# A change to a kernel

A Trainium2 kernel in Tile. Each change is traced through the code before it is run; then its result is given, and at the end why.

## The inputs

From the reference program:

~~~python
kernel_name = 'mk_adj_preln_d2_adj_128_641b36'
def setup_inputs(seed: int = 0):
    np.random.seed(seed)
    _w = jnp.asarray
    def _rec_inputs():
        import jax
        import jax.numpy as jnp
        _gk = jax.random.key(seed)
        x = -0.003407 + 1.001 * jax.random.normal(jax.random.fold_in(_gk, 1), (3327, 128), jnp.float32)
        _a = jax.random.bernoulli(jax.random.fold_in(_gk, 2), 0.00961827, (3327, 3327))
        _a = jnp.logical_or(_a, jnp.swapaxes(_a, -1, -2))
        _a = jnp.logical_or(_a, jnp.eye(3327, dtype=bool))
        _af = _a.astype(jnp.float32)
        _af = _af * jax.random.uniform(jax.random.fold_in(_gk, 3), (3327, 3327), jnp.float32, 0.05, 1)
        adj = _af
        return x, adj
    x, adj = _rec_inputs()
    def _L0_gnn_setup():
        import jax, jax.numpy as jnp
        import numpy as np
        N = 1024
        IN_DIM = 128
        OUT_DIM = 128
        HEADS = 4
        def _gatv2_head(x, A_shape, w1, w2, a, Wlin):
            x1 = x @ w1
            x2 = x @ w2
            E = jax.nn.leaky_relu(x1[:, None, :] + x2[None, :, :], negative_slope=0.01)
            s = E @ a
            s = jnp.tanh(s / 8.0) * 8.0
            s = jnp.exp(s) * A_shape
            s = s / jnp.sum(s, axis=-1, keepdims=True)
            out = s @ x @ Wlin.T
            return jax.nn.leaky_relu(out, negative_slope=0.01)
        key = jax.random.key(seed)
        ks = jax.random.split(key, 7)
        x = jax.random.normal(ks[0], (N, IN_DIM), dtype=jnp.float32)
        A_shape = jax.random.uniform(ks[1], (N, N), dtype=jnp.float32)
        w1 = jax.random.normal(ks[2], (HEADS, IN_DIM, OUT_DIM), dtype=jnp.float32)
        w2 = jax.random.normal(ks[3], (HEADS, IN_DIM, OUT_DIM), dtype=jnp.float32)
        a = jax.random.normal(ks[4], (HEADS, OUT_DIM), dtype=jnp.float32)
        Wlin = jax.random.normal(ks[5], (HEADS, OUT_DIM, IN_DIM), dtype=jnp.float32) * (1.0 / np.sqrt(IN_DIM))
        w = jax.random.normal(ks[6], (OUT_DIM * HEADS, OUT_DIM), dtype=jnp.float32)
        return {'x': x, 'A_shape': A_shape, 'w1': w1, 'w2': w2, 'a': a, 'Wlin': Wlin, 'w': w}
    _L0_gnn_all = _L0_gnn_setup()
    _L0_gnn_in = {k: v for k, v in _L0_gnn_all.items() if k in ('w1', 'w2', 'a', 'Wlin', 'w', )}
    del _L0_gnn_all
    def _L1_gnn_setup():
        import jax, jax.numpy as jnp
        import numpy as np
        N = 8192
        IN_DIM = 128
        OUT_DIM = 128
        EDGE_P = 0.002
        key = jax.random.key(seed)
        k1, k2, k3, k4 = jax.random.split(key, 4)
        H = jax.random.normal(k1, (N, IN_DIM), dtype=jnp.float32)
        A = (jax.random.uniform(k2, (N, N)) < EDGE_P).astype(jnp.float32)
        limit = np.sqrt(6.0 / (IN_DIM + OUT_DIM)).astype(np.float32)
        W = jax.random.uniform(k3, (OUT_DIM, IN_DIM), minval=-limit, maxval=limit, dtype=jnp.float32)
        bound = 1.0 / np.sqrt(IN_DIM)
        b = jax.random.uniform(k4, (OUT_DIM,), minval=-bound, maxval=bound, dtype=jnp.float32)
        return {'H': H, 'A': A, 'W': W, 'b': b}
    _L1_gnn_all = _L1_gnn_setup()
    _L1_gnn_in = {k: v for k, v in _L1_gnn_all.items() if k in ('W', 'b', )}
    del _L1_gnn_all
    return {
        "x": x,
        "adj": adj,
        "L0_gnn_w1": _L0_gnn_in["w1"],
        "L0_gnn_w2": _L0_gnn_in["w2"],
        "L0_gnn_a": _L0_gnn_in["a"],
        "L0_gnn_Wlin": _L0_gnn_in["Wlin"],
        "L0_gnn_w": _L0_gnn_in["w"],
        "L1_gnn_W": _L1_gnn_in["W"],
        "L1_gnn_b": _L1_gnn_in["b"],
    }
~~~

## The kernel

This version passes the check below. Parts that the changes do not touch are left out, as marked.

~~~python
from contextlib import ExitStack
import concourse.bass as bass
import concourse.tile as tile
from concourse import mybir
from concourse.bass import ds
from concourse.masks import make_identity
from concourse._compat import with_exitstack
F32 = mybir.dt.float32
AF = mybir.ActivationFunctionType
OP = mybir.AluOpType
AX = mybir.AxisListType
PSUM = bass.MemoryType.PSUM
P = 128
SLOPE = 0.01
CAP = 8.0
EPS = 1e-5
BANK = 512
def _inv_sqrt(nc, pool, out, v):
    shape = list(v.shape)
    root = pool.tile(shape, F32, name="is_root")
    nc.scalar.activation(root, v, AF.Sqrt)
    r = pool.tile(shape, F32, name="is_r")
    nc.vector.reciprocal(r, root)
    q = pool.tile(shape, F32, name="is_q")
    nc.vector.tensor_mul(q, r, r)
    nc.vector.tensor_mul(q, q, v)
    nc.vector.tensor_scalar(q, q, -0.5, 1.5, op0=OP.mult, op1=OP.add)
    nc.vector.tensor_mul(out, r, q)
def _norm_relu(nc, pool, out, x):
    _, nb, d = x.shape
    big = [P, nb, d]
    tot = pool.tile([P, nb], F32, name="ln_tot")
    nc.vector.tensor_reduce(tot, x, AX.X, OP.add)
    mean = pool.tile([P, nb], F32, name="ln_mean")
    nc.vector.tensor_scalar(mean, tot, 1.0 / d, None, op0=OP.mult)
    nc.vector.tensor_sub(out, x, mean[:, :, None].to_broadcast(big))
    sq = pool.tile(big, F32, name="ln_sq")
    nc.scalar.activation(sq, out, AF.Square)
    sqs = pool.tile([P, nb], F32, name="ln_sqs")
    nc.vector.tensor_reduce(sqs, sq, AX.X, OP.add)
    var = pool.tile([P, nb], F32, name="ln_var")
    nc.vector.tensor_scalar(var, sqs, 1.0 / d, EPS, op0=OP.mult, op1=OP.add)
    rstd = pool.tile([P, nb], F32, name="ln_rstd")
    _inv_sqrt(nc, pool, rstd, var)
    nc.vector.scalar_tensor_tensor(out, out, 0.0, rstd[:, :, None].to_broadcast(big), op0=OP.max, op1=OP.mult)
SLOTS = 32
EXTRA = 40
HALF = 64
OVT = 3
ROW = 198
FEAT = 64
WORK = 133
def _dense_layer0(tc, nc, x, adj, w1, w2, a, wlin, w, x_sb, ident):
    NP, D = x.shape
    H = w1.shape[0]
    NB = NP // P
    BIG = [P, NB, D]
    parts, at = [], 0
# ... lines 59 to 62 left out
    x_v = x.rearrange("(b p) d -> p b d", p=P)
    for lo in range(0, NB, 13):
        hi = min(NB, lo + 13)
        nc.sync.dma_start(x_sb[:, lo:hi, :], x_v[:, lo:hi, :])
    with ExitStack() as l0:
        res = l0.enter_context(tc.tile_pool(name="d_res", bufs=1))
        h_sb = res.tile(BIG, F32, name="d_h")
        hT = res.tile([P, NP], F32, name="d_hT")
        x2T = res.tile([P, H, NP], F32, name="d_x2T")
        w1_sb = res.tile([P, H, D], F32, name="d_w1")
        wlinT = res.tile([P, H, D], F32, name="d_wlinT")
        w_sb = res.tile([P, H, D], F32, name="d_w")
        aT = res.tile([P, H], F32, name="d_aT")
        lin = res.tile([P, H, P], F32, name="d_lin")
        sel = res.tile([P, H, 63], F32, name="d_sel")
        nc.scalar.dma_start(w1_sb, w1.rearrange("h k d -> k h d"))
        nc.scalar.dma_start(w_sb, w.rearrange("(h k) d -> k h d", k=P))
        with tc.tile_pool(name="d_pre", bufs=1) as pre, tc.tile_pool(
            name="d_pre_ps", bufs=4, space=PSUM
        ) as pre_ps:
            w2_sb = pre.tile([P, H, D], F32, name="d_w2")
            nc.scalar.dma_start(w2_sb, w2.rearrange("h k d -> k h d"))
            wlin_sb = pre.tile([P, H, D], F32, name="d_wlin")
            nc.scalar.dma_start(wlin_sb, wlin.rearrange("h o d -> o h d"))
            a_sb = pre.tile([H, D], F32, name="d_a")
            nc.scalar.dma_start(a_sb, a)
            pt = pre_ps.tile([P, H, P], F32, name="d_pre_t")
# ... lines 90 to 92 left out
            pt = pre_ps.tile([P, H, P], F32, name="d_pre_t")
# ... lines 94 to 99 left out
            for b0 in range(0, NB, 4):
                n = min(4, NB - b0)
                pt = pre_ps.tile([P, 4, P], F32, name="d_pre_t")
# ... lines 103 to 105 left out
                for h in range(H):
                    px = pre_ps.tile([P, BANK], F32, name="d_pre_x")
                    nc.tensor.matmul(px[:, :n * P], w2_sb[:, h, :], hT[:, b0 * P:(b0 + n) * P], start=True, stop=True)
                    nc.scalar.copy(x2T[:, h, b0 * P:(b0 + n) * P], px[:, :n * P])
        blk = l0.enter_context(tc.tile_pool(name="d_blk", bufs=1))
        rpool = l0.enter_context(tc.tile_pool(name="d_rpool", bufs=4))
        spool = l0.enter_context(tc.tile_pool(name="d_spool", bufs=2))
        tpool = l0.enter_context(tc.tile_pool(name="d_tpool", bufs=2))
        ps_sc = l0.enter_context(tc.tile_pool(name="d_ps_sc", bufs=2, space=PSUM))
        ps_tr = l0.enter_context(tc.tile_pool(name="d_ps_tr", bufs=1, space=PSUM))
        ps_acc = l0.enter_context(tc.tile_pool(name="d_ps_acc", bufs=1, space=PSUM))
        x_flat = x_sb.rearrange("p b d -> p (b d)")
        with tc.For_i(0, NB, 1) as ib:
            adjb = blk.tile([P, NP], F32, name="d_adjb")
            nc.sync.dma_start(adjb, adj[ds(ib * P, P), :])
            hTb = blk.tile([P, P], F32, name="d_hTb")
            nc.vector.tensor_copy(hTb, hT[:, ds(ib * P, P)])
            pu = ps_tr.tile([P, H, P], F32, name="d_tr")
            for h in range(H):
                nc.tensor.matmul(pu[:, h, :], w1_sb[:, h, :], hTb, start=True, stop=True)
            x1T = blk.tile([P, H, P], F32, name="d_x1T")
            nc.vector.tensor_copy(x1T, pu)
            pp = ps_acc.tile([P, P], F32, name="d_acc")
            for h in range(H):
                nc.tensor.matmul(pp[:, h:h + 1], x1T[:, h, :], aT[:, h:h + 1], start=True, stop=True)
            bias = blk.tile([P, H], F32, name="d_bias")
            nc.vector.tensor_scalar(bias, pp[:, :H], SLOPE / CAP, None, op0=OP.mult)
            outT = blk.tile([P, H, P], F32, name="d_outT")
            for h in range(H):
                s = spool.tile([P, NP], F32, name="d_s")
                for c0, width in parts:
                    chunks = [(o, min(BANK, width - o)) for o in range(0, width, BANK)]
                    ps = ps_sc.tile([P, 3, BANK], F32, name="d_ps")
                    for c, (o, n) in enumerate(chunks):
                        nc.tensor.matmul(ps[:, c, :n], lin[:, h, :], x2T[:, h, c0 + o:c0 + o + n], start=True, stop=False)
                    for m in range(32):
                        rs = []
                        for g in range(4):
                            r = rpool.tile([P, 3 * BANK - 256], F32, name="d_r")
# ... lines 145 to 164 left out
                tot = tpool.tile([P, 1], F32, name="d_tot")
                nc.vector.scalar_tensor_tensor(s, s, 1.0, adjb, op0=OP.mult, op1=OP.mult, accum_out=tot)
                inv = tpool.tile([P, 1], F32, name="d_inv")
                nc.vector.reciprocal(inv, tot)
                pa = ps_acc.tile([P, P], F32, name="d_acc")
                for j0 in range(0, NB, 4):
                    n = min(4, NB - j0)
                    pt = ps_tr.tile([P, 4, P], F32, name="d_tr")
                    for k in range(n):
                        nc.tensor.transpose(pt[:, k, :], s[:, (j0 + k) * P:(j0 + k + 1) * P], ident)
                    sT = tpool.tile([P, 4, P], F32, name="d_sT")
# ... lines 176 to 178 left out
                aggT = tpool.tile([P, P], F32, name="d_aggT")
                nc.vector.tensor_copy(aggT, pa)
                po = ps_tr.tile([P, 4, P], F32, name="d_tr")
                nc.tensor.matmul(po[:, 0, :], aggT, wlinT[:, h, :], start=True, stop=True)
                o1 = tpool.tile([P, P], F32, name="d_o1")
                nc.vector.tensor_scalar(o1, po[:, 0, :], inv, None, op0=OP.mult)
                o2 = tpool.tile([P, P], F32, name="d_o2")
                nc.vector.scalar_tensor_tensor(o2, o1, SLOPE, o1, op0=OP.mult, op1=OP.max)
                pq = ps_tr.tile([P, 4, P], F32, name="d_tr")
                nc.tensor.transpose(pq[:, 0, :], o2, ident)
                nc.vector.tensor_copy(outT[:, h, :], pq[:, 0, :])
            py = ps_acc.tile([P, P], F32, name="d_acc")
            for h in range(H):
                nc.tensor.matmul(py, outT[:, h, :], w_sb[:, h, :], start=(h == 0), stop=(h == H - 1))
            nc.vector.tensor_add(x_flat[:, ds(ib * P, P)], x_flat[:, ds(ib * P, P)], py)
def _sparse_layer0(tc, nc, x, adj, w1, w2, a, wlin, w, x_sb, deg, flag, ident):
    NP, D = x.shape
    H = w1.shape[0]
    NB = NP // P
    BIG = [P, NB, D]
    SEG = NP // 64
    NT = 32
    NG = 9
    NTAB = 2
    with ExitStack() as l0:
        res = l0.enter_context(tc.tile_pool(name="res", bufs=1))
        dram = l0.enter_context(tc.tile_pool(name="dram", bufs=1, space=bass.MemoryType.DRAM))
        tables = [dram.tile([2 * (NP + 1), ROW], F32, name=f"table{k}") for k in range(NTAB)]
        hT_d = dram.tile([P, NP], F32, name="hT_d")
        w1_sb = res.tile([P, H, D], F32, name="w1_sb")
        w2_sb = res.tile([P, H, D], F32, name="w2_sb")
        wlinT = res.tile([P, H, D], F32, name="wlinT")
        w_sb = res.tile([P, H, D], F32, name="w_sb")
        sel = res.tile([P, H, 63], F32, name="sel")
        p_all = res.tile([P, NB, 2 * H], F32, name="p_all")
        code = res.tile([P, NP], mybir.dt.uint16, name="code")
        iota_e = res.tile([P, 2 * OVT * P], F32, name="iota_e")
        epos = res.tile([P, 2 * OVT], F32, name="epos")
        tmask = res.tile([P, 16], F32, name="tmask")
        modsel = res.tile([P, P], F32, name="modsel")
        qmask = res.tile([P, 8], F32, name="qmask")
        hoff = res.tile([P, 2], F32, name="hoff")
        ones = res.tile([P, P], F32, name="ones")
        lower = res.tile([P, P], F32, name="lower")
        rowid = res.tile([P, 1], F32, name="rowid")
# ... lines 224 to 241 left out
        pa = l0.enter_context(tc.tile_pool(name="pa", bufs=1))
        pb = l0.enter_context(tc.tile_pool(name="pb", bufs=2))
        pat = l0.enter_context(tc.tile_pool(name="pat", bufs=2))
        ph = l0.enter_context(tc.tile_pool(name="ph", bufs=2))
        pr = l0.enter_context(tc.tile_pool(name="pr", bufs=2))
        pv = l0.enter_context(tc.tile_pool(name="pv", bufs=1))
        ps_tr = l0.enter_context(tc.tile_pool(name="ps_tr", bufs=2, space=PSUM))
        ps_z = l0.enter_context(tc.tile_pool(name="ps_z", bufs=3, space=PSUM))
        ps_s = l0.enter_context(tc.tile_pool(name="ps_s", bufs=1, space=PSUM))
        ps_m = l0.enter_context(tc.tile_pool(name="ps_m", bufs=1, space=PSUM))
        ps_a = l0.enter_context(tc.tile_pool(name="ps_a", bufs=1, space=PSUM))
        class Blk:
            pass
        def load(b):
            blks[b].adjb = pa.tile([P, NP], F32, name="adjb")
            nc.sync.dma_start(blks[b].adjb, adj[b * P:(b + 1) * P, :])
        def prep(b, k):
            adjb = blks[b].adjb
            hTb = pb.tile([P, P], F32, name="hTb")
            nc.sync.dma_start(hTb, hT_d[:, b * P:(b + 1) * P])
            csum = pb.tile([P, 4], F32, name="csum")
            nc.scalar.activation(adjb, adjb, AF.Copy, accum_out=deg[:, b:b + 1])
            yield
            tab = tables[b % NTAB]
            k.tab = tab
            tab_v = [tab[t0:t0 + NP, :HALF].rearrange("(b p) c -> p b c", p=P) for t0 in (0, NP + 1)]
            def tables_step(j0):
                n = min(4, NB - j0)
                pt = ps_tr.tile([P, 4, P], F32, name="tr")
                for q in range(n):
                    nc.tensor.transpose(pt[:, q, :], adjb[:, (j0 + q) * P:(j0 + q + 1) * P], ident)
                at = pat.tile([P, 4, P], F32, name="at")
                nc.scalar.copy(at[:, :n, :], pt[:, :n, :])
                for hb in range(2):
                    nc.sync.dma_start(tab_v[hb][:, j0:j0 + n, :], at[:, :n, HALF * hb:HALF * hb + HALF])
            cand = pb.tile([P, 2, 256], F32, name="cand", bufs=1)
            tab_at = 0
            codes = None
            part = NP // 4
            for sgm in range(64):
                if sgm % 32 == 0:
                    codes = pa.tile([P, 2, part], mybir.dt.uint16, name="codes")
                    for i in range(2):
                        c0 = (sgm // 16 + i) * part
                        nc.vector.scalar_tensor_tensor(codes[:, i], adjb[:, c0:c0 + part], 0.0, code[:, c0:c0 + part],
                                                       op0=OP.not_equal, op1=OP.mult, accum_out=csum[:, sgm // 16 + i:sgm // 16 + i + 1])
                        yield
                nc.vector.max(cand[:, sgm // 32, 8 * (sgm % 32):8 * (sgm % 32) + 8],
                              codes.rearrange("p a b -> p (a b)")[:, sgm % 32 * SEG:(sgm % 32 + 1) * SEG])
                if sgm % 8 == 7:
                    yield
                if sgm % 8 == 3 and tab_at < NB:
                    tables_step(tab_at)
                    tab_at += 4
            while tab_at < NB:
                tables_step(tab_at)
                tab_at += 4
# ... lines 299 to 301 left out
            lists = pb.tile([P, 64 + 48], F32, name="lists")
            k.lists = lists
            for c in range(2):
                for r in range(SLOTS // 8):
                    top = lists[:, SLOTS * c + 8 * r:SLOTS * c + 8 * r + 8]
                    nc.vector.max(top, cand[:, c, :])
                    nc.vector.match_replace(out=cand[:, c, :], in_to_replace=top, in_values=cand[:, c, :], imm_value=0.0)
                    yield
            lq = pb.tile([P, 4, 8, 16], F32, name="lq", bufs=1)
            nc.vector.tensor_tensor(lq, modsel.rearrange("p (q s) -> p q s", q=8)[:, None].to_broadcast([P, 4, 8, 16]),
                                    lists[:, :64].rearrange("p (c s) -> p c s", c=4)[:, :, None, :].to_broadcast([P, 4, 8, 16]), OP.mult)
            yield
            yield
            pm = ps_m.tile([P, BANK], F32, name="pm")
            for c in range(4):
                nc.tensor.matmul(pm[:, 16 * c:16 * c + 16], lq[:, c].rearrange("p q s -> p (q s)"), tmask, start=True, stop=True)
            idx = pb.tile([P, 2, 4, 8], mybir.dt.int32, name="idx")
# ... lines 319 to 332 left out
            some = pb.tile([P, EXTRA], F32, name="some")
            cnt = pb.tile([P, 1], F32, name="cnt")
# ... lines 335 to 340 left out
            pm = ps_m.tile([P, BANK], F32, name="pm")
            nc.tensor.matmul(pm[:, :1], lower, cnt, start=True, stop=True)
            nc.vector.tensor_add(ext[:, 40:41], pm[:, :1], hoff[:, :1])
            end = pb.tile([P, 1], F32, name="end")
            nc.vector.tensor_add(end, cnt, ext[:, 40:41])
            yield
            lsum = pb.tile([P, 1], F32, name="lsum")
            nc.vector.tensor_reduce(lsum, lists[:, :64 + EXTRA], AX.X, OP.add)
            miss = pb.tile([P, 1], F32, name="miss")
# ... lines 350 to 355 left out
            oi = pb.tile([P, 2 * OVT * P], F32, name="oi")
# ... lines 357 to 362 left out
            pm = ps_m.tile([P, BANK], F32, name="pm")
# ... lines 364 to 366 left out
            ex = pb.tile([P, 2 * OVT, 48], F32, name="ex")
            nc.scalar.copy(ex, ex_ps)
            yield
            rel = pb.tile([P, 2 * OVT], F32, name="rel")
            nc.vector.tensor_sub(rel, epos, ex[:, :, 40])
            big = [P, 2 * OVT, EXTRA]
            hit = pb.tile(big, F32, name="lq", bufs=1)
# ... lines 374 to 376 left out
            hits = pb.tile([P, 2 * OVT], F32, name="hits")
            nc.vector.tensor_reduce(hits, hit, AX.X, OP.add)
            idxo = pb.tile([P, 2, OVT], mybir.dt.int32, name="idxo")
# ... lines 380 to 385 left out
            pm = ps_m.tile([P, BANK], F32, name="pm")
            nc.tensor.matmul(pm, hTb, w1_sb.rearrange("p h d -> p (h d)"), start=True, stop=True)
            x1b = pb.tile([P, H * D], F32, name="x1b")
            nc.scalar.copy(x1b, pm)
            yield
            pm = ps_m.tile([P, BANK], F32, name="pm")
            for h in range(H):
                nc.tensor.matmul(pm[:, h * P:(h + 1) * P], w1_sb[:, h, :], hTb, start=True, stop=True)
            x1n = pb.tile([P, H, P], F32, name="x1n")
            nc.scalar.activation(x1n, pm[:, :H * P].rearrange("p (h i) -> p h i", h=H), AF.Copy, scale=-1.0)
            pmx = pb.tile([P, 16, H], F32, name="pmx")
# ... lines 397 to 400 left out
            pm = ps_m.tile([P, BANK], F32, name="pm")
            nc.tensor.matmul(pm[:, :16 * H], modsel, pmx.rearrange("p t h -> p (t h)"), start=True, stop=True)
            pex = pb.tile([P, 16, H], F32, name="pex")
# ... lines 404 to 406 left out
        def gather(k, hb):
            g = pg.tile([P, NT + OVT, ROW], F32, name="g")
            for t in range(NT + OVT):
                at = k.idx[:, hb, t // 8, t % 8:t % 8 + 1] if t < NT else k.idxo[:, hb, t - NT:t - NT + 1]
                nc.gpsimd.indirect_dma_start(
                    out=g[:, t, :], out_offset=None, in_=k.tab[:, :],
                    in_offset=bass.IndirectOffsetOnAxis(ap=at, axis=0))
            k.g[hb] = g
        def stage_t(k, hb, m):
            nk = 4 if m < 8 else OVT
            g = k.g[hb]
            pt = ps_tr.tile([P, 4, P], F32, name="tr")
            for q in range(nk):
                nc.tensor.transpose(pt[:, q, :], g[:, m * 4 + q, FEAT:FEAT + D], ident)
            hte = ph.tile([P, 4, P], F32, name="hte")
            nc.scalar.copy(hte[:, :nk, :], pt[:, :nk, :])
            return hte
        def stage_z(k, hb, m, hte, slot):
# ... lines 425 to 427 left out
            for h in range(H):
                z = ps_z.tile([P, BANK], F32, name="z")
                r = pr.tile([P, BANK], F32, name=f"r{h}")
# ... lines 431 to 442 left out
        def stage_r(k, hb, m, rs):
            n = 4 * P if m < 8 else OVT * P
            if m == 0:
                k.s = ps_s.tile([P, BANK], F32, name="s")
            for h in range(H):
                nc.tensor.matmul(k.s[32 * h:32 * h + 32, :n], sel[:, h, 31 - m:63 - m], rs[h][:, :n],
                                 start=(m == 0), stop=(m == 8))
        def finish(b, k, hb):
            g = k.g[hb]
            ssb = ph.tile([P, BANK], F32, name="ssb", bufs=1)
# ... lines 453 to 455 left out
            pt = ps_tr.tile([P, 4, P], F32, name="tr")
            for q in range(4):
                nc.tensor.transpose(pt[:, q, :], ssb[:, q * P:(q + 1) * P], ident)
            sc = pb.tile([P, NT + OVT, H], F32, name="sc")
# ... lines 460 to 468 left out
            th = pb.tile([P, NT + OVT, H], F32, name="th")
            nc.scalar.activation(th, sc, AF.Tanh, scale=1.0 / CAP)
            pe = pb.tile([P, NT + OVT, H], F32, name="pe")
            nc.scalar.activation(pe, th, AF.Exp, scale=CAP)
            yield
            wq = pb.tile([P, NT, 8], F32, name="wq", bufs=1)
# ... lines 475 to 478 left out
            wt = pv.tile([P, NT, H, 8], F32, name="wt", bufs=2)
# ... lines 480 to 483 left out
            am = pb.tile([P, OVT, HALF], F32, name="am", bufs=1)
            wo = pv.tile([P, OVT, 8, H, 8], F32, name="wo")
# ... lines 486 to 491 left out
            ag = ps_a.tile([P, 2, 256], F32, name="ag")
# ... lines 493 to 503 left out
            rec = pv.tile([P, 2], F32, name="rec")
            nc.vector.reciprocal(rec, ag[:, :, WORK - 1])
            agn = pv.tile([P, 2, D], F32, name="agn")
# ... lines 507 to 509 left out
            pt = ps_tr.tile([P, 4, P], F32, name="tr")
            for u in range(2):
                nc.tensor.transpose(pt[:, u, :], agn[:, u, :], ident)
            if hb == 0:
                k.agT = pv.tile([P, 16, H, 8], F32, name="agT")
# ... lines 515 to 519 left out
            po = ps_tr.tile([P, 4, P], F32, name="tr")
            for h in range(H):
                nc.tensor.matmul(po[:, h, :].rearrange("p (t q) -> p t q", q=8), wlinT[:, h, :], k.agT[:, :, h, :],
                                 start=True, stop=True)
            outT = pv.tile([P, H, P], F32, name="outT")
            nc.scalar.copy(outT, po)
            yield
            nc.vector.scalar_tensor_tensor(outT, outT, SLOPE, outT, op0=OP.mult, op1=OP.max)
            yield
            yield
            py = ps_tr.tile([P, 4, P], F32, name="tr")
            for h in range(H):
                nc.tensor.matmul(py[:, 0, :], outT[:, h, :], w_sb[:, h, :], start=(h == 0), stop=(h == H - 1))
            nc.vector.tensor_add(x_sb[:, b, :], x_sb[:, b, :], py[:, 0, :])
            yield
        blks = []
        for b in range(NB):
            k = Blk()
            k.g, k.ready = {}, False
            blks.append(k)
        NPREP = 58
        SLOTP = 6 * 2 * NG
        AHEAD = 0.5
        preps = [prep(b, blks[b]) for b in range(NB)]
        done = [0] * NB
        state = {"slot": 0, "fetched": 0, "limit": 3}
        ends = []
        def advance(upto):
            for b in range(NB):
                while done[b] < NPREP and b * NPREP + done[b] < upto:
                    if next(preps[b], "end") == "end":
                        done[b] = NPREP
                    else:
                        done[b] += 1
                        assert done[b] < NPREP
        def fetch():
            while state["fetched"] < min(state["limit"], 2 * NB) and blks[state["fetched"] // 2].ready:
                gather(blks[state["fetched"] // 2], state["fetched"] % 2)
                state["fetched"] += 1
        def allow():
            state["limit"] += 1
        def slot():
            state["slot"] += 1
            t = state["slot"] / SLOTP
            while ends and next(ends[0], "end") == "end":
                ends.pop(0)
            advance(NPREP * (1 + t + min(1.0, t) * AHEAD))
            fetch()
        groups = [(b, hb, m) for b in range(NB) for hb in range(2) for m in range(NG)]
        with tc.tile_pool(name="pre", bufs=1) as pre:
            load(0)
            rq3 = pre.tile([P, 8, 16], F32, name="rq3")
            nc.gpsimd.affine_select(rq3, ones[:, :1].to_broadcast([P, 8, 16]), [[-1, 8], [-8, 16]], OP.is_equal, 0.0,
                                    base=0, channel_multiplier=1)
            rq = pre.tile([P, 8], F32, name="rq")
            nc.vector.tensor_reduce(rq, rq3, AX.X, OP.add)
            nc.vector.tensor_copy(modsel.rearrange("p (q s) -> p q s", q=8), rq[:, :, None].to_broadcast([P, 8, 16]))
            wlin_sb = pre.tile([P, H, D], F32, name="wlin_sb")
            nc.scalar.dma_start(wlin_sb, wlin.rearrange("h o d -> o h d"))
            a_sb = pre.tile([H, D], F32, name="a_sb")
            nc.scalar.dma_start(a_sb, a)
            a_bc = pre.tile([P, H, D], F32, name="a_bc")
            nc.scalar.dma_start(a_bc, a[None, :, :].to_broadcast([P, H, D]))
            aT = pre.tile([P, H], F32, name="aT")
            pt = ps_z.tile([P, BANK], F32, name="z").rearrange("p (h i) -> p h i", h=H)
            for h in range(H):
                nc.tensor.transpose(pt[:, h, :], wlin_sb[:, h, :], ident)
            nc.vector.tensor_copy(wlinT, pt)
            pt = ps_z.tile([P, BANK], F32, name="z").rearrange("p (h i) -> p h i", h=H)
            nc.tensor.transpose(pt[:, 1, :H], a_sb, ident[:H, :H])
            nc.vector.tensor_copy(aT, pt[:, 1, :H])
            nc.vector.memset(sel, 0.0)
            nc.vector.tensor_scalar(sel[:, :, 31], aT, 1.0 - SLOPE, None, op0=OP.mult)
            wa = pre.tile([P, 3 * H], F32, name="wa")
            prod = pre.tile([P, H, D], F32, name="prod")
            nc.vector.tensor_mul(prod, w2_sb, a_bc)
            nc.vector.tensor_reduce(wa[:, :H], prod, AX.X, OP.add)
            nc.vector.tensor_mul(prod, w1_sb, a_bc)
            nc.vector.tensor_reduce(wa[:, H:2 * H], prod, AX.X, OP.add)
            nc.vector.tensor_scalar(wa[:, 2 * H:], wa[:, H:2 * H], SLOPE, None, op0=OP.mult)
            nc.vector.tensor_scalar(wa[:, :H], wa[:, :H], SLOPE, None, op0=OP.mult)
            hq = pre.tile([P, NB, ROW - FEAT], F32, name="hq")
            nc.vector.memset(hq[:, :, P:], 1.0)
            cen = pre.tile(BIG, F32, name="cen")
            tot = pre.tile([P, NB], F32, name="tot")
# ... lines 605 to 607 left out
            sq = pre.tile(BIG, F32, name="sq")
            nc.scalar.activation(sq, cen, AF.Square)
            var = pre.tile([P, NB], F32, name="var")
            nc.vector.tensor_reduce(var, sq, AX.X, OP.add)
            nc.vector.tensor_scalar(var, var, 1.0 / D, EPS, op0=OP.mult, op1=OP.add)
            rstd = pre.tile([P, NB], F32, name="rstd")
            _inv_sqrt(nc, pre, rstd, var)
            hT = pre.tile([P, NP], F32, name="hT")
            zero = pre.tile([1, ROW], F32, name="zero")
# ... lines 617 to 620 left out
            for b0 in range(0, NB, 4):
# ... lines 622 to 625 left out
                pt = ps_z.tile([P, BANK], F32, name="z").rearrange("p (h i) -> p h i", h=4)
# ... lines 627 to 629 left out
                px = ps_z.tile([P, BANK], F32, name="z")[:, :12 * H].rearrange("p (k c) -> p k c", k=4)
# ... lines 631 to 641 left out
        pg = l0.enter_context(tc.tile_pool(name="pg", bufs=3))
        with tc.manual_schedule():
# ... lines 644 to 646 left out
            for i in range(-1, n + 1):
# ... lines 648 to 651 left out
                if 0 <= i < n:
                    b, hb, m = groups[i]
                    rs[i] = stage_z(blks[b], hb, m, ht.pop(i), slot)
                if 0 <= i - 1 < n:
                    b, hb, m = groups[i - 1]
                    stage_r(blks[b], hb, m, rs.pop(i - 1))
                    if m == NG - 1:
                        ends.append(finish(b, blks[b], hb))
                    slot()
            while ends:
                slot()
@with_exitstack
def kernel_body(
    ctx: ExitStack,
    tc: tile.TileContext,
    x: bass.AP,
    adj: bass.AP,
    w1: bass.AP,
    w2: bass.AP,
    a: bass.AP,
    wlin: bass.AP,
    w: bass.AP,
    gw: bass.AP,
    gb: bass.AP,
    out: bass.AP,
):
    nc = tc.nc
    NP, D = x.shape
    NB = NP // P
    BIG = [P, NB, D]
    const = ctx.enter_context(tc.tile_pool(name="const", bufs=1))
    ident = const.tile([P, P], F32, name="ident")
    make_identity(nc, ident)
    x_sb = const.tile(BIG, F32, name="x_sb")
    x_v = x.rearrange("(b p) d -> p b d", p=P)
    for lo in range(0, NB, 13):
        hi = min(NB, lo + 13)
        nc.sync.dma_start(x_sb[:, lo:hi, :], x_v[:, lo:hi, :])
    deg = const.tile([P, NB], F32, name="deg")
    flag = const.tile([P, 1], F32, name="flag")
    gwT = const.tile([P, D], F32, name="gwT")
    gb_sb = const.tile([P, D], F32, name="gb_sb")
    nc.scalar.dma_start(gb_sb, gb[None, :].to_broadcast([P, D]))
    _sparse_layer0(tc, nc, x, adj, w1, w2, a, wlin, w, x_sb, deg, flag, ident)
    with tc.tile_pool(name="chk", bufs=1) as chk, tc.tile_pool(name="chk_ps", bufs=1, space=PSUM) as chk_ps:
        gw_sb = chk.tile([P, D], F32, name="gw_sb")
        nc.scalar.dma_start(gw_sb, gw)
        pt = chk_ps.tile([P, P], F32, name="chk_t")
        nc.tensor.transpose(pt, gw_sb, ident)
        nc.vector.tensor_copy(gwT, pt)
        nc.vector.tensor_scalar(deg, deg, 1.0, None, op0=OP.add)
        one = chk.tile([P, 1], F32, name="one")
        nc.vector.memset(one, 1.0)
        pf = chk_ps.tile([1, 1], F32, name="chk_f")
        nc.tensor.matmul(pf, flag, one, start=True, stop=True)
        missed = chk.tile([1, 1], mybir.dt.int32, name="missed")
        nc.vector.tensor_copy(missed, pf)
        rv = nc.values_load(missed[0:1, 0:1], min_val=0, max_val=2 * NP)
    with tc.If(rv > 0):
        _dense_layer0(tc, nc, x, adj, w1, w2, a, wlin, w, x_sb, ident)
    with ExitStack() as l1:
        res = l1.enter_context(tc.tile_pool(name="res1", bufs=1))
        apool = l1.enter_context(tc.tile_pool(name="apool", bufs=3))
        tpool = l1.enter_context(tc.tile_pool(name="tpool1", bufs=4))
        ps_t = l1.enter_context(tc.tile_pool(name="ps_t", bufs=4, space=PSUM))
        ps_o = l1.enter_context(tc.tile_pool(name="ps_o", bufs=2, space=PSUM))
        pos = res.tile([P, NB], F32, name="pos")
        nc.vector.tensor_scalar(pos, deg, 0.0, None, op0=OP.is_gt)
        safe = res.tile([P, NB], F32, name="safe")
        nc.vector.tensor_scalar(safe, pos, -1.0, 1.0, op0=OP.mult, op1=OP.add)
        lifted = res.tile([P, NB], F32, name="lifted")
        nc.vector.tensor_scalar(lifted, deg, 0.0, None, op0=OP.max)
        nc.vector.tensor_add(safe, safe, lifted)
        dinv = res.tile([P, NB], F32, name="dinv")
        _inv_sqrt(nc, res, dinv, safe)
        nc.vector.tensor_mul(dinv, dinv, pos)
        h1 = res.tile(BIG, F32, name="h1")
        _norm_relu(nc, res, h1, x_sb)
        hw = res.tile(BIG, F32, name="hw")
        for b0 in range(0, NB, 4):
            n = min(4, NB - b0)
            pt = ps_t.tile([P, 4, P], F32, name="pt")
            for k in range(n):
                nc.tensor.transpose(pt[:, k, :], h1[:, b0 + k, :], ident)
            h1T = tpool.tile([P, 4, P], F32, name="tT")
            nc.scalar.copy(h1T[:, :n, :], pt[:, :n, :])
            for k in range(n):
                po = ps_o.tile([P, D], F32, name="po")
# ... lines 740 to 742 left out
        for ib in range(NB):
            adjb = apool.tile([P, NP], F32, name="adj1")
            nc.sync.dma_start(adjb, adj[ib * P:(ib + 1) * P, :])
            po = ps_o.tile([P, D], F32, name="po")
            for j0 in range(0, NB, 4):
                n = min(4, NB - j0)
                pt = ps_t.tile([P, 4, P], F32, name="pt")
                for k in range(n):
                    nc.tensor.transpose(pt[:, k, :], adjb[:, (j0 + k) * P:(j0 + k + 1) * P], ident)
                aT1 = tpool.tile([P, 4, P], F32, name="tT")
                if (j0 // 4) % 2:
                    nc.scalar.copy(aT1[:, :n, :], pt[:, :n, :])
                else:
                    nc.vector.tensor_copy(aT1[:, :n, :], pt[:, :n, :])
                for k in range(n):
                    nc.tensor.matmul(po, aT1[:, k, :], hw[:, j0 + k, :], start=(j0 + k == 0), stop=(j0 + k == NB - 1))
            t = tpool.tile([P, D], F32, name="t")
            nc.vector.tensor_add(t, po, hw[:, ib, :])
            t2 = tpool.tile([P, D], F32, name="t2")
            nc.scalar.activation(t2, t, AF.Relu, scale=dinv[:, ib:ib + 1])
            y = tpool.tile([P, D], F32, name="y")
            nc.vector.tensor_add(y, t2, x_sb[:, ib, :])
            nc.scalar.dma_start(out[ib * P:(ib + 1) * P, :], y)
_N, _D = 3327, 128
_NPAD = 3328
def kernel(x, adj, L0_gnn_w1, L0_gnn_w2, L0_gnn_a, L0_gnn_Wlin, L0_gnn_w, L1_gnn_W, L1_gnn_b):
    import numpy as _np
    import concourse.bacc as _bacc
    import concourse.tile as _tile
    from concourse.bass_utils import run_bass_kernel_spmd as _run
    xp = _np.zeros((_NPAD, _D), _np.float32)
    xp[:_N] = _np.asarray(x)
    ap = _np.zeros((_NPAD, _NPAD), _np.float32)
    ap[:_N, :_N] = _np.asarray(adj)
    for i in range(_N, _NPAD):
        ap[i, i] = 1.0
    given = {
        "x": xp, "adj": ap, "w1": L0_gnn_w1, "w2": L0_gnn_w2, "a": L0_gnn_a, "Wlin": L0_gnn_Wlin,
        "w": L0_gnn_w, "W": L1_gnn_W, "b": L1_gnn_b,
    }
    nc = _bacc.Bacc("TRN2", target_bir_lowering=False, num_devices=1)
    arrays, args = {}, []
    for name, v in given.items():
        v = _np.ascontiguousarray(v)
        arrays[f"in_{name}_dram"] = v
        args.append(nc.dram_tensor(f"in_{name}_dram", v.shape, mybir.dt.from_np(v.dtype), kind="ExternalInput").ap())
    args.append(nc.dram_tensor("out_0_dram", (_NPAD, _D), F32, kind="ExternalOutput").ap())
    with _tile.TileContext(nc) as tc:
        kernel_body(tc, *args)
    r = _run(nc, [arrays], core_ids=[0])
    return r.results[0]["out_0_dram"][:_N]
~~~

## The check

Each version is built for the chip and then run in the instruction-level simulator with its race detector on. The run must end, and the outputs must be finite and agree with the reference within bounds. A version can fail by a data race, a semaphore race, a deadlock, NaN or inf, wrong values, a read of memory that it has not written, or a refusal by the build. The simulator fills memory that was never written with NaN and refuses most reads of bytes that still belong to an earlier tile. Tile gives a tile its slot at its first write; tiles of one tag take their slots in the order in which the code first writes them, while other ready work may be reordered; a deadlock over slots is found when the kernel is built.

## Change 1, to the kernel above

~~~diff
--- before.py
+++ after.py
@@ -191,7 +191,7 @@
             for h in range(H):
                 nc.tensor.matmul(py, outT[:, h, :], w_sb[:, h, :], start=(h == 0), stop=(h == H - 1))
             nc.vector.tensor_add(x_flat[:, ds(ib * P, P)], x_flat[:, ds(ib * P, P)], py)
-def _sparse_layer0(tc, nc, x, adj, w1, w2, a, wlin, w, x_sb, deg, flag, ident):
+def _sparse_layers(tc, nc, x, adj, w1, w2, a, wlin, w, gw, gb_sb, gwT, x_sb, dinv, flag, ident, out):
     NP, D = x.shape
     H = w1.shape[0]
     NB = NP // P
@@ -205,6 +205,9 @@
         dram = l0.enter_context(tc.tile_pool(name="dram", bufs=1, space=bass.MemoryType.DRAM))
         tables = [dram.tile([2 * (NP + 1), ROW], F32, name=f"table{k}") for k in range(NTAB)]
         hT_d = dram.tile([P, NP], F32, name="hT_d")
+        xn_d = dram.tile([NP, D], F32, name="xn_d")
+        NS = -(-NB // 4)
+        AT_d = dram.tile([NS * NP, 4 * P], F32, name="AT_d")
         w1_sb = res.tile([P, H, D], F32, name="w1_sb")
         w2_sb = res.tile([P, H, D], F32, name="w2_sb")
         wlinT = res.tile([P, H, D], F32, name="wlinT")
@@ -252,6 +255,16 @@
         ps_a = l0.enter_context(tc.tile_pool(name="ps_a", bufs=1, space=PSUM))
         class Blk:
             pass
+        def inv_root(y, v):
+            n = v.shape[1]
+            yi, vi = y.bitcast(mybir.dt.int32), v.bitcast(mybir.dt.int32)
+            nc.vector.tensor_scalar(yi, vi, 1, None, op0=OP.arith_shift_right)
+            nc.vector.tensor_scalar(yi, yi, -1.0, float(0x5F3759DF), op0=OP.mult, op1=OP.add)
+            q = pb.tile([P, n], F32, name="q")
+            for _ in range(3):
+                nc.vector.tensor_mul(q, y, y)
+                nc.vector.scalar_tensor_tensor(q, q, -0.5, v, op0=OP.mult, op1=OP.mult)
+                nc.vector.scalar_tensor_tensor(y, q, 1.5, y, op0=OP.add, op1=OP.mult)
         def load(b):
             blks[b].adjb = pa.tile([P, NP], F32, name="adjb")
             nc.sync.dma_start(blks[b].adjb, adj[b * P:(b + 1) * P, :])
@@ -260,7 +273,8 @@
             hTb = pb.tile([P, P], F32, name="hTb")
             nc.sync.dma_start(hTb, hT_d[:, b * P:(b + 1) * P])
             csum = pb.tile([P, 4], F32, name="csum")
-            nc.scalar.activation(adjb, adjb, AF.Copy, accum_out=deg[:, b:b + 1])
+            deg = pb.tile([P, 1], F32, name="deg")
+            nc.scalar.activation(adjb, adjb, AF.Copy, accum_out=deg)
             yield
             tab = tables[b % NTAB]
             k.tab = tab
@@ -274,6 +288,9 @@
                 nc.scalar.copy(at[:, :n, :], pt[:, :n, :])
                 for hb in range(2):
                     nc.sync.dma_start(tab_v[hb][:, j0:j0 + n, :], at[:, :n, HALF * hb:HALF * hb + HALF])
+                at0 = (b // 4) * NP
+                nc.sync.dma_start(AT_d[at0 + j0 * P:at0 + (j0 + n) * P, b % 4 * P:b % 4 * P + P].rearrange("(b p) c -> p b c", p=P),
+                                  at[:, :n, :])
             cand = pb.tile([P, 2, 256], F32, name="cand", bufs=1)
             tab_at = 0
             codes = None
@@ -299,6 +316,13 @@
                 yield
             if b + 1 < NB:
                 load(b + 1)
+            dv = pb.tile([P, 3], F32, name="dv", bufs=4)
+            nc.vector.tensor_scalar(dv[:, :1], deg, 1.0, None, op0=OP.add)
+            nc.vector.tensor_scalar(dv[:, 1:2], dv[:, :1], 0.0, None, op0=OP.is_gt)
+            nc.vector.tensor_scalar(dv[:, 2:], dv[:, 1:2], -1.0, 1.0, op0=OP.mult, op1=OP.add)
+            nc.vector.scalar_tensor_tensor(dv[:, :1], dv[:, :1], 0.0, dv[:, 2:], op0=OP.max, op1=OP.add)
+            k.dv = dv
+            yield
             lists = pb.tile([P, 64 + 48], F32, name="lists")
             k.lists = lists
             for c in range(2):
@@ -530,14 +554,41 @@
             py = ps_tr.tile([P, 4, P], F32, name="tr")
             for h in range(H):
                 nc.tensor.matmul(py[:, 0, :], outT[:, h, :], w_sb[:, h, :], start=(h == 0), stop=(h == H - 1))
-            nc.vector.tensor_add(x_sb[:, b, :], x_sb[:, b, :], py[:, 0, :])
+            xn = pv.tile([P, D], F32, name="xn")
+            st = pb.tile([P, 3], F32, name="st")
+            nc.vector.scalar_tensor_tensor(xn, x_sb[:, b, :], 1.0, py[:, 0, :], op0=OP.mult, op1=OP.add, accum_out=st[:, :1])
+            nc.sync.dma_start(xn_d[b * P:(b + 1) * P, :], xn)
+            yield
+            nc.vector.tensor_scalar(st[:, :1], st[:, :1], -1.0 / D, None, op0=OP.mult)
+            cen = pv.tile([P, D], F32, name="cen1")
+            nc.vector.tensor_scalar(cen, xn, st[:, :1], None, op0=OP.add)
+            sq = pv.tile([P, D], F32, name="sq1")
+            nc.vector.scalar_tensor_tensor(sq, cen, 1.0, cen, op0=OP.mult, op1=OP.mult, accum_out=st[:, 1:2])
+            nc.vector.tensor_scalar(st[:, 1:2], st[:, 1:2], 1.0 / D, EPS, op0=OP.mult, op1=OP.add)
+            nc.vector.tensor_copy(st[:, 2:], k.dv[:, :1])
+            yield
+            rs = pb.tile([P, 2], F32, name="rs")
+            inv_root(rs, st[:, 1:])
+            nc.vector.tensor_scalar(cen, cen, 0.0, rs[:, :1], op0=OP.max, op1=OP.mult)
+            nc.vector.tensor_mul(dinv[:, b:b + 1], rs[:, 1:], k.dv[:, 1:2])
+            yield
+            yield
+            pt = ps_tr.tile([P, 4, P], F32, name="tr")
+            nc.tensor.transpose(pt[:, 0, :], cen, ident)
+            nc.scalar.copy(sq, pt[:, 0, :])
+            yield
+            yield
+            ph1 = ps_tr.tile([P, 4, P], F32, name="tr")
+            nc.tensor.matmul(ph1[:, 0, :], sq, gwT, start=True, stop=True)
+            nc.vector.tensor_add(cen, ph1[:, 0, :], gb_sb)
+            nc.vector.tensor_scalar(x_sb[:, b, :], cen, dinv[:, b:b + 1], None, op0=OP.mult)
             yield
         blks = []
         for b in range(NB):
             k = Blk()
             k.g, k.ready = {}, False
             blks.append(k)
-        NPREP = 58
+        NPREP = 59
         SLOTP = 6 * 2 * NG
         AHEAD = 0.5
         preps = [prep(b, blks[b]) for b in range(NB)]
@@ -556,6 +607,9 @@
             while state["fetched"] < min(state["limit"], 2 * NB) and blks[state["fetched"] // 2].ready:
                 gather(blks[state["fetched"] // 2], state["fetched"] % 2)
                 state["fetched"] += 1
+            while 2 * NB <= state["fetched"] < min(state["limit"], 2 * NB + len(pieces)):
+                strip(*pieces[state["fetched"] - 2 * NB])
+                state["fetched"] += 1
         def allow():
             state["limit"] += 1
         def slot():
@@ -565,6 +619,54 @@
                 ends.pop(0)
             advance(NPREP * (1 + t + min(1.0, t) * AHEAD))
             fetch()
+        PIECE = 13
+        pieces = [(s, j0, min(PIECE, NB - j0)) for s in range(NS) for j0 in range(0, NB, PIECE)]
+        strips = {}
+        def strip(s, j0, n):
+            g = pg.tile([P, NT + OVT, ROW], F32, name="g")
+            v = g.rearrange("p t c -> p (t c)")[:, :n * 4 * P].rearrange("p (j i) -> p j i", j=n)
+            w = min(4, NB - 4 * s) * P
+            for k, lo in enumerate(range(0, n, 4)):
+                hi = min(n, lo + 4)
+                eng = nc.scalar if k % 2 else nc.sync
+                eng.dma_start(v[:, lo:hi, :w], AT_d[s * NP + (j0 + lo) * P:s * NP + (j0 + hi) * P, :w].rearrange("(j p) i -> p j i", p=P))
+            strips[s, j0] = v
+        def strip_out(s, po):
+            n = min(4, NB - 4 * s)
+            ot = ph.tile([P, 4, P], F32, name="hte")
+            nc.scalar.copy(ot[:, :n, :], po[:, :n * P].rearrange("p (b i) -> p b i", b=n))
+            xo = pr.tile([P, BANK], F32, name="r0").rearrange("p (b d) -> p b d", b=4)[:, :n]
+            rows = slice(4 * s * P, (4 * s + n) * P)
+            nc.sync.dma_start(xo, xn_d[rows, :].rearrange("(b p) d -> p b d", p=P))
+            yield
+            yield
+            pt = ps_tr.tile([P, 4, P], F32, name="tr")
+            for k in range(n):
+                nc.tensor.transpose(pt[:, k, :], ot[:, k, :], ident)
+            t = pr.tile([P, BANK], F32, name="r1").rearrange("p (b d) -> p b d", b=4)[:, :n]
+            nc.vector.tensor_add(t, pt[:, :n, :], x_sb[:, 4 * s:4 * s + n, :])
+            nc.vector.tensor_tensor(t, t, dinv[:, 4 * s:4 * s + n, None].to_broadcast([P, n, D]), OP.mult)
+            nc.vector.scalar_tensor_tensor(xo, t, 0.0, xo, op0=OP.max, op1=OP.add)
+            nc.scalar.dma_start(out[rows, :].rearrange("(b p) d -> p b d", p=P), xo)
+        def layer1():
+            ending = []
+            for s in range(NS):
+                w = min(4, NB - 4 * s) * P
+                po = ps_z.tile([P, BANK], F32, name="z")
+                for j in range(NB):
+                    if j == NB - 1 and s == 0:
+                        yield "all"
+                    nc.tensor.matmul(po[:, :w], x_sb[:, j, :], strips[s, j - j % PIECE][:, j % PIECE, :w],
+                                     start=(j == 0), stop=(j == NB - 1))
+                    if j % PIECE == PIECE - 1 or j == NB - 1:
+                        allow()
+                    while ending and next(ending[0], "end") == "end":
+                        ending.pop(0)
+                    yield "one"
+                ending.append(strip_out(s, po))
+            for e in ending:
+                for _ in e:
+                    pass
         groups = [(b, hb, m) for b in range(NB) for hb in range(2) for m in range(NG)]
         with tc.tile_pool(name="pre", bufs=1) as pre:
             load(0)
@@ -578,6 +680,8 @@
             nc.scalar.dma_start(wlin_sb, wlin.rearrange("h o d -> o h d"))
             a_sb = pre.tile([H, D], F32, name="a_sb")
             nc.scalar.dma_start(a_sb, a)
+            gw_sb = pre.tile([P, D], F32, name="gw_sb")
+            nc.scalar.dma_start(gw_sb, gw)
             a_bc = pre.tile([P, H, D], F32, name="a_bc")
             nc.scalar.dma_start(a_bc, a[None, :, :].to_broadcast([P, H, D]))
             aT = pre.tile([P, H], F32, name="aT")
@@ -586,7 +690,9 @@
                 nc.tensor.transpose(pt[:, h, :], wlin_sb[:, h, :], ident)
             nc.vector.tensor_copy(wlinT, pt)
             pt = ps_z.tile([P, BANK], F32, name="z").rearrange("p (h i) -> p h i", h=H)
+            nc.tensor.transpose(pt[:, 0, :], gw_sb, ident)
             nc.tensor.transpose(pt[:, 1, :H], a_sb, ident[:H, :H])
+            nc.vector.tensor_copy(gwT, pt[:, 0, :])
             nc.vector.tensor_copy(aT, pt[:, 1, :H])
             nc.vector.memset(sel, 0.0)
             nc.vector.tensor_scalar(sel[:, :, 31], aT, 1.0 - SLOPE, None, op0=OP.mult)
@@ -658,73 +764,25 @@
                     if m == NG - 1:
                         ends.append(finish(b, blks[b], hb))
                     slot()
+            lay = layer1()
+            todo = "one"
             while ends:
                 slot()
-@with_exitstack
-def kernel_body(
-    ctx: ExitStack,
-    tc: tile.TileContext,
-    x: bass.AP,
-    adj: bass.AP,
-    w1: bass.AP,
-    w2: bass.AP,
-    a: bass.AP,
-    wlin: bass.AP,
-    w: bass.AP,
-    gw: bass.AP,
-    gb: bass.AP,
-    out: bass.AP,
-):
-    nc = tc.nc
-    NP, D = x.shape
+                if todo == "one":
+                    todo = next(lay)
+            for _ in lay:
+                fetch()
+def _dense_layer1(tc, nc, adj, gb_sb, gwT, x_sb, dinv, ident, out):
+    NP = adj.shape[0]
     NB = NP // P
+    D = gwT.shape[1]
     BIG = [P, NB, D]
-    const = ctx.enter_context(tc.tile_pool(name="const", bufs=1))
-    ident = const.tile([P, P], F32, name="ident")
-    make_identity(nc, ident)
-    x_sb = const.tile(BIG, F32, name="x_sb")
-    x_v = x.rearrange("(b p) d -> p b d", p=P)
-    for lo in range(0, NB, 13):
-        hi = min(NB, lo + 13)
-        nc.sync.dma_start(x_sb[:, lo:hi, :], x_v[:, lo:hi, :])
-    deg = const.tile([P, NB], F32, name="deg")
-    flag = const.tile([P, 1], F32, name="flag")
-    gwT = const.tile([P, D], F32, name="gwT")
-    gb_sb = const.tile([P, D], F32, name="gb_sb")
-    nc.scalar.dma_start(gb_sb, gb[None, :].to_broadcast([P, D]))
-    _sparse_layer0(tc, nc, x, adj, w1, w2, a, wlin, w, x_sb, deg, flag, ident)
-    with tc.tile_pool(name="chk", bufs=1) as chk, tc.tile_pool(name="chk_ps", bufs=1, space=PSUM) as chk_ps:
-        gw_sb = chk.tile([P, D], F32, name="gw_sb")
-        nc.scalar.dma_start(gw_sb, gw)
-        pt = chk_ps.tile([P, P], F32, name="chk_t")
-        nc.tensor.transpose(pt, gw_sb, ident)
-        nc.vector.tensor_copy(gwT, pt)
-        nc.vector.tensor_scalar(deg, deg, 1.0, None, op0=OP.add)
-        one = chk.tile([P, 1], F32, name="one")
-        nc.vector.memset(one, 1.0)
-        pf = chk_ps.tile([1, 1], F32, name="chk_f")
-        nc.tensor.matmul(pf, flag, one, start=True, stop=True)
-        missed = chk.tile([1, 1], mybir.dt.int32, name="missed")
-        nc.vector.tensor_copy(missed, pf)
-        rv = nc.values_load(missed[0:1, 0:1], min_val=0, max_val=2 * NP)
-    with tc.If(rv > 0):
-        _dense_layer0(tc, nc, x, adj, w1, w2, a, wlin, w, x_sb, ident)
     with ExitStack() as l1:
         res = l1.enter_context(tc.tile_pool(name="res1", bufs=1))
         apool = l1.enter_context(tc.tile_pool(name="apool", bufs=3))
         tpool = l1.enter_context(tc.tile_pool(name="tpool1", bufs=4))
         ps_t = l1.enter_context(tc.tile_pool(name="ps_t", bufs=4, space=PSUM))
         ps_o = l1.enter_context(tc.tile_pool(name="ps_o", bufs=2, space=PSUM))
-        pos = res.tile([P, NB], F32, name="pos")
-        nc.vector.tensor_scalar(pos, deg, 0.0, None, op0=OP.is_gt)
-        safe = res.tile([P, NB], F32, name="safe")
-        nc.vector.tensor_scalar(safe, pos, -1.0, 1.0, op0=OP.mult, op1=OP.add)
-        lifted = res.tile([P, NB], F32, name="lifted")
-        nc.vector.tensor_scalar(lifted, deg, 0.0, None, op0=OP.max)
-        nc.vector.tensor_add(safe, safe, lifted)
-        dinv = res.tile([P, NB], F32, name="dinv")
-        _inv_sqrt(nc, res, dinv, safe)
-        nc.vector.tensor_mul(dinv, dinv, pos)
         h1 = res.tile(BIG, F32, name="h1")
         _norm_relu(nc, res, h1, x_sb)
         hw = res.tile(BIG, F32, name="hw")
@@ -763,6 +821,50 @@
             y = tpool.tile([P, D], F32, name="y")
             nc.vector.tensor_add(y, t2, x_sb[:, ib, :])
             nc.scalar.dma_start(out[ib * P:(ib + 1) * P, :], y)
+@with_exitstack
+def kernel_body(
+    ctx: ExitStack,
+    tc: tile.TileContext,
+    x: bass.AP,
+    adj: bass.AP,
+    w1: bass.AP,
+    w2: bass.AP,
+    a: bass.AP,
+    wlin: bass.AP,
+    w: bass.AP,
+    gw: bass.AP,
+    gb: bass.AP,
+    out: bass.AP,
+):
+    nc = tc.nc
+    NP, D = x.shape
+    NB = NP // P
+    BIG = [P, NB, D]
+    const = ctx.enter_context(tc.tile_pool(name="const", bufs=1))
+    ident = const.tile([P, P], F32, name="ident")
+    make_identity(nc, ident)
+    x_sb = const.tile(BIG, F32, name="x_sb")
+    x_v = x.rearrange("(b p) d -> p b d", p=P)
+    for lo in range(0, NB, 13):
+        hi = min(NB, lo + 13)
+        nc.sync.dma_start(x_sb[:, lo:hi, :], x_v[:, lo:hi, :])
+    dinv = const.tile([P, NB], F32, name="dinv")
+    flag = const.tile([P, 1], F32, name="flag")
+    gwT = const.tile([P, D], F32, name="gwT")
+    gb_sb = const.tile([P, D], F32, name="gb_sb")
+    nc.scalar.dma_start(gb_sb, gb[None, :].to_broadcast([P, D]))
+    _sparse_layers(tc, nc, x, adj, w1, w2, a, wlin, w, gw, gb_sb, gwT, x_sb, dinv, flag, ident, out)
+    with tc.tile_pool(name="chk", bufs=1) as chk, tc.tile_pool(name="chk_ps", bufs=1, space=PSUM) as chk_ps:
+        one = chk.tile([P, 1], F32, name="one")
+        nc.vector.memset(one, 1.0)
+        pf = chk_ps.tile([1, 1], F32, name="chk_f")
+        nc.tensor.matmul(pf, flag, one, start=True, stop=True)
+        missed = chk.tile([1, 1], mybir.dt.int32, name="missed")
+        nc.vector.tensor_copy(missed, pf)
+        rv = nc.values_load(missed[0:1, 0:1], min_val=0, max_val=2 * NP)
+    with tc.If(rv > 0):
+        _dense_layer0(tc, nc, x, adj, w1, w2, a, wlin, w, x_sb, ident)
+        _dense_layer1(tc, nc, adj, gb_sb, gwT, x_sb, dinv, ident, out)
 _N, _D = 3327, 128
 _NPAD = 3328
 def kernel(x, adj, L0_gnn_w1, L0_gnn_w2, L0_gnn_a, L0_gnn_Wlin, L0_gnn_w, L1_gnn_W, L1_gnn_b):
~~~

### Trace

1. The hunks, in order.
- Renamed `_sparse_layers`; takes `gw, gb_sb, gwT, dinv, out`.
- New DRAM tiles `xn_d` [3328,128] and `AT_d` [7·3328,512].
- `inv_root`: int32 seed, three Newton steps, tag `q`.
- `deg` becomes a `pb` tile [P,1].
- `tables_step` also stores `at` into `AT_d`.
- `dv` [P,3], `bufs=4`, one new `yield`.
- `finish`: tags `xn`, `cen1`, `sq1`, `st`, `rs`; two more `tr` tiles; writes `xn_d`, `dinv`, `x_sb[:, b]`.
- `NPREP = 59`.
- `fetch` goes on to `strip`.
- `strip`, `strip_out`, `layer1`: tags `g`, `hte`, `r0`, `r1`, `z`, `tr`; writes `out`.
- `gw_sb` load and `gwT` transpose move into `pre`.
- Tail loop drives `layer1`; old layer 1 becomes `_dense_layer1` under the `If`.

2. Does SBUF still fit? Bytes per partition while `pg` is open, printed tiles padded to 32.
- `const` 15008, `res` 21504, `pa` 16640, `pat` 4096, `ph` 6144, `pr` 16384, `pg` 3·27744 = 83232.
- `pv`: 16416 + 3·512 = 17952.
- `pb`: 30272 + 384 (`deg` 64, `dv` 128, `st` 64, `rs` 64, `q` 64) = 30656.
- Total 211616. The Trainium skill, "SBUF — State Buffer", gives about 208 KiB usable, 212992, and gives it as approximate. The margin is about 1,200 bytes.
- During `pre`, `pg` is not open; `gw_sb` adds 512 there.
- PSUM gains no tag: 2+3+1+1+1 = 8 banks.

3. Does the `prep` count hold? One `yield` is added and `NPREP` goes from 58 to 59, so `assert done[b] < NPREP` keeps its slack. `deg` is written by `accum_out=deg` at the start of `prep` and read by `dv[:, :1]` in the same `prep`.

4. Are four `dv` slots enough? `advance` runs to t+1.5 blocks. `dv` of block b is last read in `finish(b, 1)`, shortly after t = b+1. `dv` of b+4 cannot be written before t+1.5 ≥ b+4, that is t = b+2.5. The slot is free by then. With d = deg+1 > 0, the columns become d, 1, 0, as `safe` and `pos` were.

5. Is `AT_d` written where it is read? The transpose gives `at[p, q, i] = adj[b·128+i, (j0+q)·128+p]`.
- b=0, j0=0: rows 0..511, columns 0..127.
- b=13: `at0` = 3·3328, columns 128..255.
- b=25, j0=24, n=2: rows 6·3328+3072 to 7·3328, columns 128..255, ending at the tile's last row.
- Strip s=6 has `w` = 256 and reads `:w`, the columns of b=24 and 25. The unwritten columns 256..511 are never read.
- Strips begin only when `2 * NB <= state["fetched"]`, after the gathers of block 25. Its table is complete by then, so every store is traced before the first strip read, on a pool tile that Tile tracks.

6. Does a strip fit `g`? 13·512 = 6656 floats against 35·198 = 6930. There are 14 pieces, (s,0,13) and (s,13,13). The loads cover lo = 0, 4, 8, 12, the last with hi = 13. The matmul reads `[:, j % PIECE, :w]`, exactly the loaded bytes.

7. Is each strip traced before its lookup, and can its slot wait block a queue? The old call of `allow` is left out.
- All 52 gathers need `limit` ≥ 52. From 3, one call per half reaches 55 at the end and 54 once half (25,0) is done, which admits pieces 0 and 1 before `layer1` starts.
- `layer1` adds one at j=12 and j=25, each right after the last matmul that reads a piece. Pieces 2 and 3 are then admitted before s=1 needs them, and so on to piece 13, through `for _ in lay: fetch()`.
- From piece 3 on, the slot is released by matmuls traced earlier, so the ACT and SP queues wait only backwards.
- For pieces 0 to 2 the same depends on where the unseen `allow` stands against the last read of `g`. The printed lines show no cycle.

8. Does `layer1` read `x_sb[:, j]` only after it holds the layer-1 operand? `finish(24, 1)` was queued 103 slots before the tail, and each `slot()` advances it one step, so blocks 0..24 are done. For j=25, `yield "all"` stops `next(lay)` until `ends` is empty. If `ends` empties earlier, the write is already traced. `strip_out(0)` starts later still, so its reads of `xn_d`, `dinv` and `x_sb` follow their writes.

9. PSUM use. `po` takes one `z` bank, 512 fp32 columns, with `start=(j == 0)`. The matmuls of `finish` in between go to other tiles, hence other banks, and their start flags clear nothing of `po`. `po` of s is copied out at s+1, j=0, so two of three `z` slots are live at most. In `pre`, two single transposes write disjoint columns of one bank. The Trainium skill, "PSUM — Partial Sum Buffer", states that a first matmul clears bits and not data, so `gwT` survives.

10. Are the operands legal? Each new VectorE op has at most one PSUM input (`py`, `ph1`, `pt`). All DMAs are fp32 to fp32 between SBUF and DRAM, on the SP or ACT queue. GpSimd gets no new work. In `inv_root` the shift stands alone, int32 to int32. The mult and add run in fp32, losing about 2^7 in the seed's low bits, and the result lies below 2^31. The builder's acceptance of these two int32 forms is something the Trainium skill does not say.

11. Are the values right?
- The seed error of about 3.4e-2 falls to 1.7e-3, 5e-6, then rounding level.
- `st[:, :1]` is the row sum, then −mean. `st[:, 1:2]` is var+EPS > 0. `st[:, 2:]` is the safe degree. All are written before `inv_root(rs, st[:, 1:])`.
- `cen` becomes relu·rstd, and `sq` then holds its transpose.
- `matmul(ph1, sq, gwT)` gives h1·Wᵀ; bias and `dinv` follow. The old counterpart (lines 740 to 742) is left out.
- `po[d, i] = Σ_j x_sb[j, d]·adj[i, j]`, transposed back, plus the self term, times `dinv`, relu, plus `xn`. This matches the old `t`, `t2`, `y`.
- s=6 writes rows 3072..3327, so all of `out` is covered.
- The padded row has degree 2 and var ≥ EPS, which stays finite.

12. Neighbours and removed code. The chains on VectorE in `inv_root` and `finish` are read-after-write on pool tiles, for which Tile emits the semaphores; `manual_schedule` keeps the traced order tested above. The removed `deg + 1` and `dinv` block is replaced by `dv` and `finish`. If `rv > 0`, `_dense_layer0` reloads `x_sb` from `x`, `dinv` is already complete, and the `If` block, scheduled as one unit, overwrites `out`.

13. Weighing. No fault follows from the printed lines. The open risks, in the order they would be met, are a refusal over the SBUF margin of about 1,200 bytes or the int32 ops, then a slot deadlock at pieces 0 to 2. The riskiest new access is the matmul's read of `x_sb[:, 25, :]` at s=0, closed by `yield "all"`. The forecast is a pass.

Verdict before the run: it passes the check (chance of passing: 64 in 100).

### Result

The version passed the check. It also gave the right result on a Trainium2 chip.

## Why change 1 passed

A near version deadlocked:

~~~text
DeadlockException: Deadlock detected!
Tile dv_1881 (needed by I-1882, InstTensorScalarPtr from kernel.py::320) is waiting for a slot of tag 'dv' (without tag= or offset=, a tile's tag is its name) of pool 'pb' (bufs=2); all of that tag's slots are held by dv_1019, dv_476.
Tile z_1918 (needed by I-1920, InstMatmult from kernel.py::461) is waiting for a slot of tag 'z' (without tag= or offset=, a tile's tag is its name) of pool 'ps_z' (bufs=3); all of that tag's slots are held by z_1886, z_1906, z_1912.
If the tiles on a line above must be live at the same time, raise bufs= for their tag or give some of them another tag.
  line 892, in kernel: with _tile.TileContext(nc) as tc:
~~~

From that version to this one:

~~~diff
--- before.py
+++ after.py
@@ -317,5 +317,5 @@
             if b + 1 < NB:
                 load(b + 1)
-            dv = pb.tile([P, 3], F32, name="dv")
+            dv = pb.tile([P, 3], F32, name="dv", bufs=4)
             nc.vector.tensor_scalar(dv[:, :1], deg, 1.0, None, op0=OP.add)
             nc.vector.tensor_scalar(dv[:, 1:2], dv[:, :1], 0.0, None, op0=OP.is_gt)
~~~

The weakest place is the lifetime of `dv`. It is written in `prep` and last read in `finish` by `nc.vector.tensor_mul(dinv[:, b:b + 1], rs[:, 1:], k.dv[:, 1:2])`, so it lives from before t = b until just after t = b+1. From t = 1 on, `advance` runs `prep` up to t+1.5 blocks. The `dv` write of block b+2 sits partway through its `prep`, after 13 of its yields, so near t = b+0.72 (t = 0.81 for block 2) and before t = b+1. Three tiles are then live at once.

The rule is Tile's, and the message shows it: a tile takes its slot at its first write and waits when every slot of its tag is held. With the pool's `bufs=2`, dv_1881 waits for dv_1019 and dv_476, likely block 2 behind blocks 1 and 0. Its write, I-1882, is a VectorE instruction traced ahead of the VectorE reads in `finish` that would free the oldest slot. The wait of z_1918 is likely a consequence; the message does not say so. That build gives no program.

`bufs=4` closes it: block b+4 cannot write before t+1.5 ≥ b+4, that is t = b+2.5, long after block b is released. `bufs=3` is not run. The other new `pb` tags (`deg`, `st`, `rs`, `q`) are written and last read within one `prep` or one `finish`.

The trace in hindsight. Step 4 decided it: t = b+2.5 against a last read just after t = b+1 closes the deadlock of the near version. Step 2 recounts to 211616 bytes with about 1,200 spare, but it covers printed tiles only, and the limit is approximate. Step 7 rested on the left-out call of `allow`, once per half by guess. Step 8 assumed that `finish` ends within 103 slots; some of its yields are left out. Step 11 could not compare with the left-out old `hw` lines. The result settles the three open doubts: the space fits, the build accepts the int32 forms in `inv_root`, and the first three strip pieces do not deadlock. The chip run gave right values too.

To carry over. When a change adds a tile that a run-ahead stage writes and a much later stage reads, count how many blocks hold it at once from the run-ahead constants (`AHEAD`, `NPREP`, `SLOTP`) and compare that with the tag's `bufs`, which otherwise is the pool's value.
